# A change to a kernel

A Trainium2 kernel in Tile for eight cores. Each change is traced through the code before it is run; then its result is given, and at the end why.

## The inputs

From the reference program:

~~~python
kernel_name = 'mk_sandwich_d1_jaxref_r8_6a41fa'
~~~

The reference program's inputs, by name, type and shape, before any split over the cores:

~~~text
L0_attn_x: bfloat16 [16, 256, 128]
L0_attn_w_q: bfloat16 [128, 128]
L0_attn_b_q: bfloat16 [128]
L0_attn_w_k: bfloat16 [128, 128]
L0_attn_b_k: bfloat16 [128]
L0_attn_w_v: bfloat16 [128, 128]
L0_attn_b_v: bfloat16 [128]
L0_attn_w_o: bfloat16 [128, 128]
L0_attn_b_o: bfloat16 [128]
L0_ffn_gate_w: bfloat16 [32, 128]
L0_ffn_e_bias: bfloat16 [32]
L0_ffn_up_w: bfloat16 [32, 64, 128]
L0_ffn_down_w: bfloat16 [32, 128, 64]
L0_ffn_shared_up_w: bfloat16 [256, 128]
L0_ffn_shared_down_w: bfloat16 [128, 256]
~~~

## The kernel

This version passes the check below.

~~~python
from concourse import mybir
from concourse.masks import make_identity
AF = mybir.ActivationFunctionType
ALU = mybir.AluOpType
BF = mybir.dt.bfloat16
F32 = mybir.dt.float32
RS8 = 1.0 / (8.0 ** 0.5)
def input_shard_spec():
    return {"L0_attn_x": (("core_a", "core_b", "hbm"), None, None)}
def kernel(tc, ins, outs):
    nc = tc.nc
    out = outs[0]
    with (
        tc.sbuf_pool(name="const", bufs=1) as cp,
        tc.sbuf_pool(name="work", bufs=2) as wp,
        tc.sbuf_pool(name="pts", bufs=4) as pp4,
        tc.psum_pool(name="ps_s", bufs=2) as ps_s,
        tc.psum_pool(name="ps_m", bufs=2) as ps_m,
        tc.psum_pool(name="ps_t", bufs=1) as ps_t,
        tc.psum_pool(name="ps_a", bufs=1) as ps_a,
    ):
        ident = cp.tile([128, 128], BF, name="ident")
        make_identity(nc, ident[:])
        eps = cp.tile([128, 1], F32, name="eps")
        nc.vector.memset(eps[:], 1e-5)
        nc.scalar.preload_act_table_set("natural_log_exp_and_others")
        x = cp.tile([128, 2, 2, 128], BF, name="x")
        nc.sync.dma_start(out=x[:], in_=ins["L0_attn_x"].rearrange("b (p tt) d -> p b tt d", tt=2))
        w4 = cp.tile([128, 4, 128], BF, name="w4")
        nc.scalar.dma_start(out=w4[:, 0, :], in_=ins["L0_attn_w_q"][:, :])
        nc.sync.dma_start(out=w4[:, 1, :], in_=ins["L0_attn_w_k"][:, :])
        brow = cp.tile([1, 2, 128], BF, name="brow")
        bias_pad = cp.tile([1, 2, 128], BF, name="bias_pad")
        nc.scalar.dma_start(out=brow[:, 0, :], in_=ins["L0_attn_b_q"][:].unsqueeze(0))
        nc.sync.dma_start(out=brow[:, 1, :], in_=ins["L0_attn_b_k"][:].unsqueeze(0))
        nc.sync.dma_start(out=w4[:, 2, :], in_=ins["L0_attn_w_v"][:, :])
        nc.gpsimd.dma_start(out=bias_pad[:, 0, :], in_=ins["L0_attn_b_v"][:].unsqueeze(0))
        nc.gpsimd.dma_start(out=bias_pad[:, 1, :], in_=ins["L0_attn_b_o"][:].unsqueeze(0))
        nc.gpsimd.dma_start(out=w4[:, 3, :], in_=ins["L0_attn_w_o"][:, :])
        gate_n = cp.tile([32, 128], BF, name="gate_n")
        nc.gpsimd.dma_start(out=gate_n[:], in_=ins["L0_ffn_gate_w"][:, :])
        ebias = cp.tile([128, 32], BF, name="ebias")
        nc.gpsimd.dma_start(out=ebias[:], in_=ins["L0_ffn_e_bias"][:].partition_broadcast(128))
        sup_n = cp.tile([128, 2, 128], BF, name="sup_n")
        nc.gpsimd.dma_start(out=sup_n[:], in_=ins["L0_ffn_shared_up_w"].rearrange("(c p) d -> p c d", p=128))
        sdn_n = cp.tile([128, 256], BF, name="sdn_n")
        nc.gpsimd.dma_start(out=sdn_n[:], in_=ins["L0_ffn_shared_down_w"][:, :])
        up_n = cp.tile([128, 16, 128], BF, name="up_n")
        dn_n = cp.tile([128, 32, 64], BF, name="dn_n")
        upv = ins["L0_ffn_up_w"].rearrange("(c two) i d -> (two i) c d", two=2)
        dnv = ins["L0_ffn_down_w"].rearrange("e h i -> h e i")
        for k in range(2):
            nc.sync.dma_start(out=up_n[:, 8 * k:8 * k + 8, :], in_=upv[:, 8 * k:8 * k + 8, :])
        for k in range(2):
            nc.sync.dma_start(out=dn_n[:, 16 * k:16 * k + 16, :], in_=dnv[:, 16 * k:16 * k + 16, :])
        onesrow = cp.tile([1, 128], BF, name="onesrow")
        nc.vector.memset(onesrow[:], 1.0)
        mhalf = cp.tile([128, 4], F32, name="mhalf")
        nc.vector.memset(mhalf[:], -0.5)
        WqA = cp.tile([128, 4, 32], BF, name="WqA")
        WqB = cp.tile([128, 4, 32], BF, name="WqB")
        WkA = cp.tile([128, 3, 4, 32], BF, name="WkA")
        WkB = cp.tile([128, 4, 32], BF, name="WkB")
        WvT = cp.tile([128, 128], BF, name="WvT")
        WoT = cp.tile([128, 128], BF, name="WoT")
        for t in (WqA, WqB, WkA, WkB):
            nc.vector.memset(t[:], 0.0)
        brp = cp.tile([1, 6, 4, 32], BF, name="brp")
        nc.vector.memset(brp[:], 0.0)
        for j in range(3):
            nc.vector.memset(brp[:, 2 + j, :, 24 + j:25 + j], 1.0)
        nc.vector.memset(brp[:, 5, :, 8:9], 1.0)
        Va = cp.tile([128, 4, 16, 9], BF, name="Va")
        nc.vector.memset(Va[:, :, :, 8:9], 1.0)
        def rstd_act(mv_var, n, tag):
            l = wp.tile([128, n], F32, name=f"ln_{tag}")
            nc.scalar.activation(out=l[:], in_=mv_var, func=AF.Ln, bias=eps[:], scale=1.0)
            r = wp.tile([128, n], F32, name=f"rs_{tag}")
            nc.scalar.activation(out=r[:], in_=l[:], func=AF.Exp, scale=-0.5)
            return r
        def rstd_pool(mv_var, n, tag):
            ve = wp.tile([128, n], F32, name=f"ve_{tag}")
            nc.vector.tensor_scalar_add(ve[:], mv_var, 1e-5)
            r = wp.tile([128, n], F32, name=f"rs_{tag}")
            nc.gpsimd.tensor_tensor(out=r[:], in0=ve[:], in1=mhalf[:, 0:n], op=ALU.pow)
            return r
        def stats(src_list, tag):
            n = len(src_list)
            mv = wp.tile([128, n, 2], F32, name=f"mv_{tag}")
            for i, s in enumerate(src_list):
                st = wp.tile([128, 6], F32, name=f"st_{tag}")
                nc.vector.bn_stats(out=st[:], in_=s)
                nc.vector.bn_aggr(out=mv[:, i, :], in_=st[:])
            return mv
        def tr_tile():
            return ps_t.tile([128, 8, 128], BF, name="tr")
        xn = cp.tile([128, 4, 128], BF, name="xn")
        xnT = [cp.tile([128, 256], BF, name=f"xnT{b}") for b in range(2)]
        def ln1(b):
            mv = stats([x[:, b, i, :] for i in range(2)], f"l1{b}")
            rstd = rstd_act(mv[:, :, 1], 2, f"l1{b}")
            for i in range(2):
                nc.vector.tensor_scalar(out=xn[:, 2 * b + i, :], in0=x[:, b, i, :], scalar1=mv[:, i, 0:1],
                                        scalar2=rstd[:, i:i + 1], op0=ALU.subtract, op1=ALU.mult)
        def ln1_t(b):
            xt = tr_tile()
            for i in range(2):
                nc.tensor.transpose(xt[:, i, :], xn[:, 2 * b + i, :], ident[:])
            nc.vector.tensor_copy(out=xnT[b][:], in_=xt[:, 0:2, :].rearrange("d i p -> d (i p)"))
        ln1(0)
        nc.vector.tensor_copy(out=brp[:, 0, :, 0:24], in_=brow[:, 0, 0:96].rearrange("o (g y) -> o g y", g=4))
        nc.vector.tensor_copy(out=brp[:, 1, :, 0:8], in_=brow[:, 0, 96:128].rearrange("o (g y) -> o g y", g=4))
        for j in range(3):
            nc.vector.tensor_copy(
                out=brp[:, 2 + j, :, 8 * j:8 * j + 8],
                in_=brow[:, 1, 0:96].rearrange("o (g j y) -> o g j y", g=4, j=3)[:, :, j, :])
        nc.vector.tensor_copy(out=brp[:, 5, :, 0:8], in_=brow[:, 1, 96:128].rearrange("o (g y) -> o g y", g=4))
        wt = ps_m.tile([128, 8, 128], BF, name="mm")
        for i in range(2):
            nc.tensor.transpose(wt[:, i, :], w4[:, i, :], ident[:])
        nc.scalar.activation(out=WqA[:, :, 0:24], in_=wt[:, 0, 0:96].rearrange("d (g y) -> d g y", g=4), func=AF.Copy)
        nc.scalar.activation(out=WqB[:, :, 0:8], in_=wt[:, 0, 96:128].rearrange("d (g y) -> d g y", g=4), func=AF.Copy)
        for j in range(3):
            nc.vector.tensor_copy(
                out=WkA[:, j, :, 8 * j:8 * j + 8],
                in_=wt[:, 1, 0:96].rearrange("d (g j y) -> d g j y", g=4, j=3)[:, :, j, :])
        nc.vector.tensor_copy(out=WkB[:, :, 0:8], in_=wt[:, 1, 96:128].rearrange("d (g y) -> d g y", g=4))
        bc_ps = ps_t.tile([128, 32], F32, name="tr")
        for i in range(6):
            nc.tensor.matmul(out=bc_ps[:, i:i + 1], lhsT=brp[:, i, :, :].rearrange("o g y -> o (g y)"),
                             rhs=onesrow[:, 0:1], start=True, stop=True)
        bcol = cp.tile([128, 6], F32, name="bcol")
        nc.vector.tensor_copy(out=bcol[:], in_=bc_ps[:, 0:6])
        ln1_t(0)
        QK = [[cp.tile([128, 256], BF, name=f"QK{i}_{b}") for i in range(6)] for b in range(2)]
        Wl = (WqA[:], WqB[:], WkA[:, 0], WkA[:, 1], WkA[:, 2], WkB[:])
        def proj(b, engines):
            for n, (i, e) in enumerate(zip((0, 2, 3, 4, 1, 5), engines)):
                pp = (ps_m if n % 2 else ps_t).tile([128, 256], F32, name="mm" if n % 2 else "tr")
                nc.tensor.matmul(out=pp[:], lhsT=Wl[i].rearrange("d g y -> d (g y)"), rhs=xnT[b][:], start=True, stop=True)
                if e == "v":
                    nc.vector.tensor_scalar_add(QK[b][i][:], pp[:], bcol[:, i:i + 1])
                else:
                    nc.scalar.activation(out=QK[b][i][:], in_=pp[:], func=AF.Identity, bias=bcol[:, i:i + 1], scale=1.0)
        def vproj(b):
            vp = ps_m.tile([128, 2, 128], F32, name="mm")
            for i in range(2):
                nc.tensor.matmul(out=vp[:, i, :], lhsT=onesrow[:], rhs=bias_pad[:, 0, :], start=True, stop=False)
                nc.tensor.matmul(out=vp[:, i, :], lhsT=xnT[b][:, 128 * i:128 * i + 128], rhs=WvT[:], start=False, stop=True)
            nc.vector.tensor_copy(out=Va[:, 2 * b:2 * b + 2, :, 0:8], in_=vp[:].rearrange("p i (h y) -> p i h y", h=16))
        def hidx(r, slot):
            return 3 * r + slot if slot < 3 else 12 + r
        o_tiles = {}
        def scores(u):
            b = u // 2
            Qs = (QK[b][0], QK[b][0], QK[b][0], QK[b][1])
            Ks = (QK[b][2], QK[b][3], QK[b][4], QK[b][5])
            pts = []
            for hf in range(2):
                for rp in range(2):
                    sp = ps_s.tile([128, 2, 2, 2, 128], F32, name="sc")
                    for st in range(2):
                        for si in range(2):
                            for ri in range(2):
                                r, slot = 2 * rp + ri, 2 * hf + si
                                nc.tensor.matmul(out=sp[:, ri, si, st, :], lhsT=Ks[slot][32 * r:32 * r + 32, 128 * st:128 * st + 128],
                                                 rhs=Qs[slot][32 * r:32 * r + 32, 128 * (u % 2):128 * (u % 2) + 128], start=True, stop=True)
                    pt = pp4.tile([128, 2, 2, 2, 128], BF, name="pt")
                    nc.scalar.activation(out=pt[:], in_=sp[:], func=AF.Exp, scale=RS8)
                    pts.append((hf, rp, pt))
            return pts
        def av(u, pts):
            b = u // 2
            o_ps = ps_a.tile([128, 16, 9], F32, name="o")
            for hf, rp, pt in pts:
                for ri in range(2):
                    for si in range(2):
                        h = hidx(2 * rp + ri, 2 * hf + si)
                        for st in range(2):
                            nc.tensor.matmul(out=o_ps[:, h, :], lhsT=pt[:, ri, si, st, :], rhs=Va[:, 2 * b + st, h, :],
                                             start=(st == 0), stop=(st == 1))
            return o_ps
        mine = cp.tile([128, 4, 128], BF, name="mine")
        def post(u, o_ps):
            rstd_f = rstd_act if u == 3 else rstd_pool
            rec = wp.tile([128, 16], F32, name="rec")
            nc.vector.reciprocal(rec[:], o_ps[:, :, 8])
            ob = wp.tile([128, 16, 8], BF, name="ob")
            nc.vector.tensor_tensor(out=ob[:], in0=o_ps[:, :, 0:8], in1=rec[:].unsqueeze(2).to_broadcast([128, 16, 8]), op=ALU.mult)
            ot = ps_t.tile([128, 128], BF, name="tr")
            nc.tensor.transpose(ot[:], ob[:].rearrange("p h y -> p (h y)"), ident[:])
            oT = wp.tile([128, 128], BF, name="oT")
            nc.vector.tensor_copy(out=oT[:], in_=ot[:])
            y = ps_t.tile([128, 128], F32, name="tr")
            nc.tensor.matmul(out=y[:], lhsT=onesrow[:], rhs=bias_pad[:, 1, :], start=True, stop=False)
            nc.tensor.matmul(out=y[:], lhsT=oT[:], rhs=WoT[:], start=False, stop=True)
            mv = stats([y[:]], "l2")
            rstd = rstd_f(mv[:, :, 1], 1, "l2")
            w = wp.tile([128, 128], F32, name="w")
            nc.vector.scalar_tensor_tensor(out=w[:], in0=y[:], scalar=rstd[:], in1=x[:, u // 2, u % 2, :], op0=ALU.mult, op1=ALU.add)
            sh = wp.tile([128, 1], F32, name="sh")
            nc.gpsimd.tensor_tensor(out=sh[:], in0=mv[:, :, 0], in1=rstd[:], op=ALU.mult)
            return w, sh
        def ffn(u, w, sh):
            rstd_f = rstd_act if u == 3 else rstd_pool
            mv = stats([w[:]], "l3")
            rstd = rstd_f(mv[:, :, 1], 1, "l3")
            hb = wp.tile([128, 128], BF, name="hb")
            nc.vector.tensor_scalar(out=hb[:], in0=w[:], scalar1=mv[:, 0, 0:1], scalar2=rstd[:], op0=ALU.subtract, op1=ALU.mult)
            ht = ps_t.tile([128, 128], BF, name="tr")
            nc.tensor.transpose(ht[:], hb[:], ident[:])
            hT = wp.tile([128, 128], BF, name="hT")
            nc.vector.tensor_copy(out=hT[:], in_=ht[:])
            lg = ps_t.tile([128, 32], F32, name="tr")
            nc.tensor.matmul(out=lg[:], lhsT=hT[:], rhs=gateT[:], start=True, stop=True)
            ab = wp.tile([128, 32], F32, name="ab")
            nc.scalar.activation(out=ab[:], in_=lg[:], func=AF.Abs)
            ea = wp.tile([128, 32], F32, name="ea")
            nc.scalar.activation(out=ea[:], in_=ab[:], func=AF.Exp, scale=-1.0)
            l0 = wp.tile([128, 32], F32, name="l0")
            nc.scalar.activation(out=l0[:], in_=ea[:], func=AF.Ln, bias=1.0, scale=1.0)
            nl = wp.tile([128, 32], F32, name="nl")
            nc.vector.scalar_tensor_tensor(out=nl[:], in0=lg[:], scalar=0.0, in1=l0[:], op0=ALU.min, op1=ALU.subtract)
            ss = wp.tile([128, 32], F32, name="ss")
            nc.scalar.activation(out=ss[:], in_=nl[:], func=AF.Exp, scale=0.5)
            sg = wp.tile([128, 32], F32, name="sg")
            nc.vector.tensor_tensor(out=sg[:], in0=ss[:], in1=ss[:], op=ALU.mult)
            sc = wp.tile([128, 8, 4], F32, name="scb")
            nc.vector.tensor_tensor(out=sc[:].rearrange("p g k -> p (g k)"), in0=sg[:], in1=ebias[:], op=ALU.add)
            mx = wp.tile([128, 8, 2], F32, name="mx")
            nc.vector.tensor_tensor(out=mx[:], in0=sc[:, :, 0:2], in1=sc[:, :, 2:4], op=ALU.max)
            g3 = wp.tile([128, 8, 3], F32, name="g3")
            nc.vector.tensor_tensor(out=g3[:, :, 1:3], in0=sc[:, :, 0:2], in1=sc[:, :, 2:4], op=ALU.add)
            nc.vector.tensor_tensor(out=g3[:, :, 0], in0=mx[:, :, 0], in1=mx[:, :, 1], op=ALU.add)
            gs = wp.tile([128, 8], F32, name="gs")
            nc.vector.tensor_reduce(out=gs[:], in_=g3[:], axis=mybir.AxisListType.X, op=ALU.max)
            g8 = wp.tile([128, 8], F32, name="g8")
            nc.vector.max(out=g8[:], in_=gs[:])
            mk = wp.tile([128, 32], F32, name="mk")
            nc.vector.scalar_tensor_tensor(out=mk[:].rearrange("p (g k) -> p g k", g=8),
                                           in0=gs[:].unsqueeze(2).to_broadcast([128, 8, 4]), scalar=g8[:, 3:4],
                                           in1=sc[:], op0=ALU.is_ge, op1=ALU.mult)
            t8 = wp.tile([128, 8], F32, name="t8")
            nc.vector.max(out=t8[:], in_=mk[:])
            sC = wp.tile([128, 32], F32, name="sC")
            nc.vector.scalar_tensor_tensor(out=sC[:], in0=mk[:], scalar=t8[:, 5:6], in1=ss[:], op0=ALU.is_ge, op1=ALU.mult)
            shp = ps_m.tile([128, 2, 128], F32, name="mm")
            for c in range(2):
                nc.tensor.matmul(out=shp[:, c, :], lhsT=supT[:, c, :], rhs=hT[:], start=True, stop=True)
            shr = wp.tile([128, 2, 128], BF, name="shr")
            nc.scalar.activation(out=shr[:], in_=shp[:], func=AF.Relu)
            shH = wp.tile([128, 2, 128], BF, name="shH")
            nc.gpsimd.tensor_tensor(out=shH[:], in0=shr[:], in1=shr[:], op=ALU.mult)
            g = wp.tile([128, 4, 512], BF, name="g")
            HT = wp.tile([128, 16, 128], BF, name="HT")
            for k in range(4):
                hp = ps_m.tile([128, 8, 64], F32, name="mm")
                nc.tensor.matmul(out=hp[:].rearrange("p e i -> p (e i)"), lhsT=hT[:],
                                 rhs=upT[:, 4 * k:4 * k + 4, :].rearrange("d c i -> d (c i)"), start=True, stop=True)
                nc.vector.scalar_tensor_tensor(out=g[:, k, :].rearrange("p (e i) -> p e i", e=8), in0=hp[:], scalar=0.0,
                                               in1=sC[:, 8 * k:8 * k + 8].unsqueeze(2).to_broadcast([128, 8, 64]),
                                               op0=ALU.max, op1=ALU.mult)
            wsel = wp.tile([128, 32], F32, name="wsel")
            ws = wp.tile([128, 1], F32, name="ws")
            nc.vector.scalar_tensor_tensor(out=wsel[:], in0=sC[:], scalar=1.0, in1=sC[:], op0=ALU.mult, op1=ALU.mult, accum_out=ws[:])
            wse = wp.tile([128, 1], F32, name="wse")
            nc.vector.tensor_scalar(out=wse[:], in0=ws[:], scalar1=1e-20, scalar2=0.4, op0=ALU.add, op1=ALU.mult)
            rw = wp.tile([128, 1], F32, name="rw")
            nc.vector.reciprocal(rw[:], wse[:])
            for k in range(2):
                t = tr_tile() if k == 0 else ps_m.tile([128, 8, 128], BF, name="mm")
                for c in range(8):
                    cc = 8 * k + c
                    nc.tensor.transpose(t[:, c, :], g[:, cc // 4, 128 * (cc % 4):128 * (cc % 4) + 128], ident[:])
                nc.scalar.activation(out=HT[:, 8 * k:8 * k + 8, :], in_=t[:], func=AF.Square)
            fs = ps_m.tile([128, 128], F32, name="mm")
            for c in range(2):
                nc.tensor.matmul(out=fs[:], lhsT=shH[:, c, :], rhs=sdnT[:, c, :], start=(c == 0), stop=(c == 1))
            fsb = wp.tile([128, 128], F32, name="fsb")
            nc.scalar.activation(out=fsb[:], in_=fs[:], func=AF.Copy)
            f = ps_m.tile([128, 128], F32, name="mm")
            for c in range(16):
                nc.tensor.matmul(out=f[:], lhsT=HT[:, c, :], rhs=dnT[:, c, :], start=(c == 0), stop=(c == 15))
            ft = wp.tile([128, 128], F32, name="ft")
            nc.vector.scalar_tensor_tensor(out=ft[:], in0=f[:], scalar=rw[:], in1=fsb[:], op0=ALU.mult, op1=ALU.add)
            x1 = wp.tile([128, 128], F32, name="x1")
            nc.vector.tensor_scalar(out=x1[:], in0=w[:], scalar1=sh[:], scalar2=None, op0=ALU.subtract)
            mv = stats([ft[:]], "l4")
            rstd = rstd_f(mv[:, :, 1], 1, "l4")
            z = wp.tile([128, 128], F32, name="z4")
            nc.vector.tensor_scalar(out=z[:], in0=ft[:], scalar1=mv[:, 0, 0:1], scalar2=rstd[:], op0=ALU.subtract, op1=ALU.mult)
            nc.vector.tensor_tensor(out=mine[:, u, :], in0=z[:], in1=x1[:], op=ALU.add)
        proj(0, "vavava")
        p0 = scores(0)
        wt2 = tr_tile()
        nc.tensor.transpose(wt2[:, 0, :], w4[:, 2, :], ident[:])
        nc.vector.tensor_copy(out=WvT[:], in_=wt2[:, 0, :])
        vproj(0)
        o0 = av(0, p0)
        ln1(1)
        ln1_t(1)
        proj(1, "vvvvvv")
        vproj(1)
        wt2 = tr_tile()
        nc.tensor.transpose(wt2[:, 0, :], w4[:, 3, :], ident[:])
        nc.vector.tensor_copy(out=WoT[:], in_=wt2[:, 0, :])
        upT = cp.tile([128, 16, 128], BF, name="upT")
        dnT = cp.tile([128, 16, 128], BF, name="dnT")
        supT = cp.tile([128, 2, 128], BF, name="supT")
        sdnT = cp.tile([128, 2, 128], BF, name="sdnT")
        gateT = cp.tile([128, 32], BF, name="gateT")
        t = tr_tile()
        for c in range(2):
            nc.tensor.transpose(t[:, c, :], sup_n[:, c, :], ident[:])
            nc.tensor.transpose(t[:, 2 + c, :], sdn_n[:, 128 * c:128 * c + 128], ident[:])
        nc.tensor.transpose(t[:, 4, 0:32], gate_n[:], ident[0:32, 0:32])
        nc.vector.tensor_copy(out=gateT[:], in_=t[:, 4, 0:32])
        nc.vector.tensor_copy(out=supT[:], in_=t[:, 0:2, :])
        nc.vector.tensor_copy(out=sdnT[:], in_=t[:, 2:4, :])
        for src, dst in ((up_n[:], upT), (dn_n[:].rearrange("h (c two) i -> h c (two i)", two=2), dnT)):
            for k in range(2):
                t = tr_tile()
                for c in range(8):
                    nc.tensor.transpose(t[:, c, :], src[:, 8 * k + c, :], ident[:])
                nc.vector.tensor_copy(out=dst[:, 8 * k:8 * k + 8, :], in_=t[:])
        w = post(0, o0)
        for u in range(4):
            ffn(u, *w)
            if u < 3:
                w = post(u + 1, av(u + 1, scores(u + 1)))
        every = cp.tile([128, 8, 512], BF, name="every")
        with tc.collective(replica_groups=[list(range(8))], shared_outs=[every[:]], sems=1) as cc:
            (recv,) = cc.sems
            inc = cc.remote_dma_broadcast_einops(every[:], mine[:].rearrange("p u d -> p (u d)"), remote_sem=recv, repeat="R p f -> S p R f")
            cc.wait_inc(recv, inc, acquire=[every[:]])
        for b in range(2):
            (nc.sync if b else nc.scalar).dma_start(out=out.rearrange("(r b) (p tt) d -> b p r (tt d)", b=2, tt=2)[b],
                              in_=every[:, :, 256 * b:256 * b + 256])
~~~

## The check

Each version is built for the chip and then run in the instruction-level simulator with its race detector on. The run must end, and the outputs must be finite and agree with the reference within bounds. A version can fail by a data race, a semaphore race, a deadlock, NaN or inf, wrong values, a read of memory that it has not written, or a refusal by the build. The simulator fills memory that was never written with NaN and refuses most reads of bytes that still belong to an earlier tile. Tile gives a tile its slot at its first write; tiles of one tag take their slots in the order in which the code first writes them, while other ready work may be reordered; a deadlock over slots is found when the kernel is built.

## Change 1, to the kernel above

~~~diff
--- before.py
+++ after.py
@@ -1,3 +1,4 @@
+import heapq
 from concourse import mybir
 from concourse.masks import make_identity
 AF = mybir.ActivationFunctionType
@@ -15,8 +16,7 @@
         tc.sbuf_pool(name="work", bufs=2) as wp,
         tc.sbuf_pool(name="pts", bufs=4) as pp4,
         tc.psum_pool(name="ps_s", bufs=2) as ps_s,
-        tc.psum_pool(name="ps_m", bufs=2) as ps_m,
-        tc.psum_pool(name="ps_t", bufs=1) as ps_t,
+        tc.psum_pool(name="ps_m", bufs=3) as ps_m,
         tc.psum_pool(name="ps_a", bufs=1) as ps_a,
     ):
         ident = cp.tile([128, 128], BF, name="ident")
@@ -55,8 +55,6 @@
             nc.sync.dma_start(out=dn_n[:, 16 * k:16 * k + 16, :], in_=dnv[:, 16 * k:16 * k + 16, :])
         onesrow = cp.tile([1, 128], BF, name="onesrow")
         nc.vector.memset(onesrow[:], 1.0)
-        mhalf = cp.tile([128, 4], F32, name="mhalf")
-        nc.vector.memset(mhalf[:], -0.5)
         WqA = cp.tile([128, 4, 32], BF, name="WqA")
         WqB = cp.tile([128, 4, 32], BF, name="WqB")
         WkA = cp.tile([128, 3, 4, 32], BF, name="WkA")
@@ -79,10 +77,8 @@
             nc.scalar.activation(out=r[:], in_=l[:], func=AF.Exp, scale=-0.5)
             return r
         def rstd_pool(mv_var, n, tag):
-            ve = wp.tile([128, n], F32, name=f"ve_{tag}")
-            nc.vector.tensor_scalar_add(ve[:], mv_var, 1e-5)
             r = wp.tile([128, n], F32, name=f"rs_{tag}")
-            nc.gpsimd.tensor_tensor(out=r[:], in0=ve[:], in1=mhalf[:, 0:n], op=ALU.pow)
+            nc.gpsimd.tensor_scalar(out=r[:], in0=mv_var, scalar1=1e-5, scalar2=-0.5, op0=ALU.add, op1=ALU.pow)
             return r
         def stats(src_list, tag):
             n = len(src_list)
@@ -93,7 +89,7 @@
                 nc.vector.bn_aggr(out=mv[:, i, :], in_=st[:])
             return mv
         def tr_tile():
-            return ps_t.tile([128, 8, 128], BF, name="tr")
+            return ps_m.tile([128, 8, 128], BF, name="mm")
         xn = cp.tile([128, 4, 128], BF, name="xn")
         xnT = [cp.tile([128, 256], BF, name=f"xnT{b}") for b in range(2)]
         def ln1(b):
@@ -125,7 +121,7 @@
                 out=WkA[:, j, :, 8 * j:8 * j + 8],
                 in_=wt[:, 1, 0:96].rearrange("d (g j y) -> d g j y", g=4, j=3)[:, :, j, :])
         nc.vector.tensor_copy(out=WkB[:, :, 0:8], in_=wt[:, 1, 96:128].rearrange("d (g y) -> d g y", g=4))
-        bc_ps = ps_t.tile([128, 32], F32, name="tr")
+        bc_ps = ps_m.tile([128, 32], F32, name="mm")
         for i in range(6):
             nc.tensor.matmul(out=bc_ps[:, i:i + 1], lhsT=brp[:, i, :, :].rearrange("o g y -> o (g y)"),
                              rhs=onesrow[:, 0:1], start=True, stop=True)
@@ -136,12 +132,13 @@
         Wl = (WqA[:], WqB[:], WkA[:, 0], WkA[:, 1], WkA[:, 2], WkB[:])
         def proj(b, engines):
             for n, (i, e) in enumerate(zip((0, 2, 3, 4, 1, 5), engines)):
-                pp = (ps_m if n % 2 else ps_t).tile([128, 256], F32, name="mm" if n % 2 else "tr")
+                pp = ps_m.tile([128, 256], F32, name="mm")
                 nc.tensor.matmul(out=pp[:], lhsT=Wl[i].rearrange("d g y -> d (g y)"), rhs=xnT[b][:], start=True, stop=True)
                 if e == "v":
                     nc.vector.tensor_scalar_add(QK[b][i][:], pp[:], bcol[:, i:i + 1])
                 else:
                     nc.scalar.activation(out=QK[b][i][:], in_=pp[:], func=AF.Identity, bias=bcol[:, i:i + 1], scale=1.0)
+                yield
         def vproj(b):
             vp = ps_m.tile([128, 2, 128], F32, name="mm")
             for i in range(2):
@@ -150,12 +147,21 @@
             nc.vector.tensor_copy(out=Va[:, 2 * b:2 * b + 2, :, 0:8], in_=vp[:].rearrange("p i (h y) -> p i h y", h=16))
         def hidx(r, slot):
             return 3 * r + slot if slot < 3 else 12 + r
-        o_tiles = {}
-        def scores(u):
+        out_o = {}
+        def attention(u):
             b = u // 2
             Qs = (QK[b][0], QK[b][0], QK[b][0], QK[b][1])
             Ks = (QK[b][2], QK[b][3], QK[b][4], QK[b][5])
-            pts = []
+            o_ps = ps_a.tile([128, 16, 9], F32, name="o")
+            out_o[u] = o_ps
+            pend = None
+            def av(hf, rp, pt):
+                for ri in range(2):
+                    for si in range(2):
+                        h = hidx(2 * rp + ri, 2 * hf + si)
+                        for st in range(2):
+                            nc.tensor.matmul(out=o_ps[:, h, :], lhsT=pt[:, ri, si, st, :], rhs=Va[:, 2 * b + st, h, :],
+                                             start=(st == 0), stop=(st == 1))
             for hf in range(2):
                 for rp in range(2):
                     sp = ps_s.tile([128, 2, 2, 2, 128], F32, name="sc")
@@ -167,90 +173,115 @@
                                                  rhs=Qs[slot][32 * r:32 * r + 32, 128 * (u % 2):128 * (u % 2) + 128], start=True, stop=True)
                     pt = pp4.tile([128, 2, 2, 2, 128], BF, name="pt")
                     nc.scalar.activation(out=pt[:], in_=sp[:], func=AF.Exp, scale=RS8)
-                    pts.append((hf, rp, pt))
-            return pts
-        def av(u, pts):
-            b = u // 2
-            o_ps = ps_a.tile([128, 16, 9], F32, name="o")
-            for hf, rp, pt in pts:
-                for ri in range(2):
-                    for si in range(2):
-                        h = hidx(2 * rp + ri, 2 * hf + si)
-                        for st in range(2):
-                            nc.tensor.matmul(out=o_ps[:, h, :], lhsT=pt[:, ri, si, st, :], rhs=Va[:, 2 * b + st, h, :],
-                                             start=(st == 0), stop=(st == 1))
-            return o_ps
+                    if pend:
+                        av(*pend)
+                    pend = (hf, rp, pt)
+                    yield 1.0
+            yield 0.9
+            av(*pend)
         mine = cp.tile([128, 4, 128], BF, name="mine")
-        def post(u, o_ps):
-            rstd_f = rstd_act if u == 3 else rstd_pool
+        def chain(u):
+            o_ps = out_o[u]
+            rstd_f = rstd_act if u >= 2 else rstd_pool
             rec = wp.tile([128, 16], F32, name="rec")
             nc.vector.reciprocal(rec[:], o_ps[:, :, 8])
+            yield 0.2
             ob = wp.tile([128, 16, 8], BF, name="ob")
             nc.vector.tensor_tensor(out=ob[:], in0=o_ps[:, :, 0:8], in1=rec[:].unsqueeze(2).to_broadcast([128, 16, 8]), op=ALU.mult)
-            ot = ps_t.tile([128, 128], BF, name="tr")
+            yield 0.2
+            ot = ps_m.tile([128, 128], BF, name="mm")
             nc.tensor.transpose(ot[:], ob[:].rearrange("p h y -> p (h y)"), ident[:])
+            yield 0.2
             oT = wp.tile([128, 128], BF, name="oT")
             nc.vector.tensor_copy(out=oT[:], in_=ot[:])
-            y = ps_t.tile([128, 128], F32, name="tr")
+            yield 0.2
+            y = ps_m.tile([128, 128], F32, name="mm")
             nc.tensor.matmul(out=y[:], lhsT=onesrow[:], rhs=bias_pad[:, 1, :], start=True, stop=False)
+            yield 0.2
             nc.tensor.matmul(out=y[:], lhsT=oT[:], rhs=WoT[:], start=False, stop=True)
+            yield 0.2
             mv = stats([y[:]], "l2")
+            yield 0.2
             rstd = rstd_f(mv[:, :, 1], 1, "l2")
+            yield 0.2
             w = wp.tile([128, 128], F32, name="w")
             nc.vector.scalar_tensor_tensor(out=w[:], in0=y[:], scalar=rstd[:], in1=x[:, u // 2, u % 2, :], op0=ALU.mult, op1=ALU.add)
+            yield 0.2
             sh = wp.tile([128, 1], F32, name="sh")
             nc.gpsimd.tensor_tensor(out=sh[:], in0=mv[:, :, 0], in1=rstd[:], op=ALU.mult)
-            return w, sh
-        def ffn(u, w, sh):
-            rstd_f = rstd_act if u == 3 else rstd_pool
+            yield 0.2
             mv = stats([w[:]], "l3")
+            yield 0.2
             rstd = rstd_f(mv[:, :, 1], 1, "l3")
+            yield 0.2
             hb = wp.tile([128, 128], BF, name="hb")
             nc.vector.tensor_scalar(out=hb[:], in0=w[:], scalar1=mv[:, 0, 0:1], scalar2=rstd[:], op0=ALU.subtract, op1=ALU.mult)
-            ht = ps_t.tile([128, 128], BF, name="tr")
+            yield 0.2
+            ht = ps_m.tile([128, 128], BF, name="mm")
             nc.tensor.transpose(ht[:], hb[:], ident[:])
+            yield 0.2
             hT = wp.tile([128, 128], BF, name="hT")
             nc.vector.tensor_copy(out=hT[:], in_=ht[:])
-            lg = ps_t.tile([128, 32], F32, name="tr")
+            yield 0.2
+            lg = ps_m.tile([128, 32], F32, name="mm")
             nc.tensor.matmul(out=lg[:], lhsT=hT[:], rhs=gateT[:], start=True, stop=True)
+            yield 0.2
             ab = wp.tile([128, 32], F32, name="ab")
             nc.scalar.activation(out=ab[:], in_=lg[:], func=AF.Abs)
+            yield 0.2
             ea = wp.tile([128, 32], F32, name="ea")
             nc.scalar.activation(out=ea[:], in_=ab[:], func=AF.Exp, scale=-1.0)
+            yield 0.2
             l0 = wp.tile([128, 32], F32, name="l0")
             nc.scalar.activation(out=l0[:], in_=ea[:], func=AF.Ln, bias=1.0, scale=1.0)
+            yield 0.2
             nl = wp.tile([128, 32], F32, name="nl")
             nc.vector.scalar_tensor_tensor(out=nl[:], in0=lg[:], scalar=0.0, in1=l0[:], op0=ALU.min, op1=ALU.subtract)
+            yield 0.2
             ss = wp.tile([128, 32], F32, name="ss")
             nc.scalar.activation(out=ss[:], in_=nl[:], func=AF.Exp, scale=0.5)
+            yield 0.2
             sg = wp.tile([128, 32], F32, name="sg")
             nc.vector.tensor_tensor(out=sg[:], in0=ss[:], in1=ss[:], op=ALU.mult)
+            yield 0.2
             sc = wp.tile([128, 8, 4], F32, name="scb")
             nc.vector.tensor_tensor(out=sc[:].rearrange("p g k -> p (g k)"), in0=sg[:], in1=ebias[:], op=ALU.add)
+            yield 0.2
             mx = wp.tile([128, 8, 2], F32, name="mx")
             nc.vector.tensor_tensor(out=mx[:], in0=sc[:, :, 0:2], in1=sc[:, :, 2:4], op=ALU.max)
+            yield 0.2
             g3 = wp.tile([128, 8, 3], F32, name="g3")
             nc.vector.tensor_tensor(out=g3[:, :, 1:3], in0=sc[:, :, 0:2], in1=sc[:, :, 2:4], op=ALU.add)
+            yield 0.2
             nc.vector.tensor_tensor(out=g3[:, :, 0], in0=mx[:, :, 0], in1=mx[:, :, 1], op=ALU.add)
+            yield 0.2
             gs = wp.tile([128, 8], F32, name="gs")
             nc.vector.tensor_reduce(out=gs[:], in_=g3[:], axis=mybir.AxisListType.X, op=ALU.max)
+            yield 0.2
             g8 = wp.tile([128, 8], F32, name="g8")
             nc.vector.max(out=g8[:], in_=gs[:])
+            yield 0.2
             mk = wp.tile([128, 32], F32, name="mk")
             nc.vector.scalar_tensor_tensor(out=mk[:].rearrange("p (g k) -> p g k", g=8),
                                            in0=gs[:].unsqueeze(2).to_broadcast([128, 8, 4]), scalar=g8[:, 3:4],
                                            in1=sc[:], op0=ALU.is_ge, op1=ALU.mult)
+            yield 0.2
             t8 = wp.tile([128, 8], F32, name="t8")
             nc.vector.max(out=t8[:], in_=mk[:])
+            yield 0.2
             sC = wp.tile([128, 32], F32, name="sC")
             nc.vector.scalar_tensor_tensor(out=sC[:], in0=mk[:], scalar=t8[:, 5:6], in1=ss[:], op0=ALU.is_ge, op1=ALU.mult)
+            yield 0.2
             shp = ps_m.tile([128, 2, 128], F32, name="mm")
             for c in range(2):
                 nc.tensor.matmul(out=shp[:, c, :], lhsT=supT[:, c, :], rhs=hT[:], start=True, stop=True)
+            yield 0.2
             shr = wp.tile([128, 2, 128], BF, name="shr")
             nc.scalar.activation(out=shr[:], in_=shp[:], func=AF.Relu)
+            yield 0.2
             shH = wp.tile([128, 2, 128], BF, name="shH")
             nc.gpsimd.tensor_tensor(out=shH[:], in0=shr[:], in1=shr[:], op=ALU.mult)
+            yield 0.2
             g = wp.tile([128, 4, 512], BF, name="g")
             HT = wp.tile([128, 16, 128], BF, name="HT")
             for k in range(4):
@@ -260,74 +291,105 @@
                 nc.vector.scalar_tensor_tensor(out=g[:, k, :].rearrange("p (e i) -> p e i", e=8), in0=hp[:], scalar=0.0,
                                                in1=sC[:, 8 * k:8 * k + 8].unsqueeze(2).to_broadcast([128, 8, 64]),
                                                op0=ALU.max, op1=ALU.mult)
+                yield 0.5
+            yield 0.2
             wsel = wp.tile([128, 32], F32, name="wsel")
             ws = wp.tile([128, 1], F32, name="ws")
             nc.vector.scalar_tensor_tensor(out=wsel[:], in0=sC[:], scalar=1.0, in1=sC[:], op0=ALU.mult, op1=ALU.mult, accum_out=ws[:])
+            yield 0.2
             wse = wp.tile([128, 1], F32, name="wse")
             nc.vector.tensor_scalar(out=wse[:], in0=ws[:], scalar1=1e-20, scalar2=0.4, op0=ALU.add, op1=ALU.mult)
+            yield 0.2
             rw = wp.tile([128, 1], F32, name="rw")
             nc.vector.reciprocal(rw[:], wse[:])
+            yield 0.2
             for k in range(2):
-                t = tr_tile() if k == 0 else ps_m.tile([128, 8, 128], BF, name="mm")
+                t = tr_tile()
                 for c in range(8):
                     cc = 8 * k + c
                     nc.tensor.transpose(t[:, c, :], g[:, cc // 4, 128 * (cc % 4):128 * (cc % 4) + 128], ident[:])
                 nc.scalar.activation(out=HT[:, 8 * k:8 * k + 8, :], in_=t[:], func=AF.Square)
+                yield 0.5
+            yield 0.2
             fs = ps_m.tile([128, 128], F32, name="mm")
             for c in range(2):
                 nc.tensor.matmul(out=fs[:], lhsT=shH[:, c, :], rhs=sdnT[:, c, :], start=(c == 0), stop=(c == 1))
+            yield 0.2
             fsb = wp.tile([128, 128], F32, name="fsb")
             nc.scalar.activation(out=fsb[:], in_=fs[:], func=AF.Copy)
+            yield 0.2
             f = ps_m.tile([128, 128], F32, name="mm")
             for c in range(16):
                 nc.tensor.matmul(out=f[:], lhsT=HT[:, c, :], rhs=dnT[:, c, :], start=(c == 0), stop=(c == 15))
+            yield 0.2
             ft = wp.tile([128, 128], F32, name="ft")
             nc.vector.scalar_tensor_tensor(out=ft[:], in0=f[:], scalar=rw[:], in1=fsb[:], op0=ALU.mult, op1=ALU.add)
+            yield 0.2
             x1 = wp.tile([128, 128], F32, name="x1")
             nc.vector.tensor_scalar(out=x1[:], in0=w[:], scalar1=sh[:], scalar2=None, op0=ALU.subtract)
+            yield 0.2
             mv = stats([ft[:]], "l4")
+            yield 0.2
             rstd = rstd_f(mv[:, :, 1], 1, "l4")
+            yield 0.2
             z = wp.tile([128, 128], F32, name="z4")
             nc.vector.tensor_scalar(out=z[:], in0=ft[:], scalar1=mv[:, 0, 0:1], scalar2=rstd[:], op0=ALU.subtract, op1=ALU.mult)
+            yield 0.2
             nc.vector.tensor_tensor(out=mine[:, u, :], in0=z[:], in1=x1[:], op=ALU.add)
-        proj(0, "vavava")
-        p0 = scores(0)
-        wt2 = tr_tile()
-        nc.tensor.transpose(wt2[:, 0, :], w4[:, 2, :], ident[:])
-        nc.vector.tensor_copy(out=WvT[:], in_=wt2[:, 0, :])
-        vproj(0)
-        o0 = av(0, p0)
-        ln1(1)
-        ln1_t(1)
-        proj(1, "vvvvvv")
-        vproj(1)
-        wt2 = tr_tile()
-        nc.tensor.transpose(wt2[:, 0, :], w4[:, 3, :], ident[:])
-        nc.vector.tensor_copy(out=WoT[:], in_=wt2[:, 0, :])
         upT = cp.tile([128, 16, 128], BF, name="upT")
         dnT = cp.tile([128, 16, 128], BF, name="dnT")
         supT = cp.tile([128, 2, 128], BF, name="supT")
         sdnT = cp.tile([128, 2, 128], BF, name="sdnT")
         gateT = cp.tile([128, 32], BF, name="gateT")
-        t = tr_tile()
-        for c in range(2):
-            nc.tensor.transpose(t[:, c, :], sup_n[:, c, :], ident[:])
-            nc.tensor.transpose(t[:, 2 + c, :], sdn_n[:, 128 * c:128 * c + 128], ident[:])
-        nc.tensor.transpose(t[:, 4, 0:32], gate_n[:], ident[0:32, 0:32])
-        nc.vector.tensor_copy(out=gateT[:], in_=t[:, 4, 0:32])
-        nc.vector.tensor_copy(out=supT[:], in_=t[:, 0:2, :])
-        nc.vector.tensor_copy(out=sdnT[:], in_=t[:, 2:4, :])
-        for src, dst in ((up_n[:], upT), (dn_n[:].rearrange("h (c two) i -> h c (two i)", two=2), dnT)):
-            for k in range(2):
-                t = tr_tile()
-                for c in range(8):
-                    nc.tensor.transpose(t[:, c, :], src[:, 8 * k + c, :], ident[:])
-                nc.vector.tensor_copy(out=dst[:, 8 * k:8 * k + 8, :], in_=t[:])
-        w = post(0, o0)
-        for u in range(4):
-            ffn(u, *w)
-            if u < 3:
-                w = post(u + 1, av(u + 1, scores(u + 1)))
+        def weights_a():
+            wt2 = tr_tile()
+            nc.tensor.transpose(wt2[:, 0, :], w4[:, 2, :], ident[:])
+            nc.vector.tensor_copy(out=WvT[:], in_=wt2[:, 0, :])
+            yield 0.3
+            vproj(0)
+            yield 0.6
+            ln1(1)
+            yield 0.6
+            ln1_t(1)
+            yield 0.6
+            for _ in proj(1, "vvvvvv"):
+                yield 0.4
+            vproj(1)
+            yield 0.4
+        def weights_b():
+            wt2 = tr_tile()
+            nc.tensor.transpose(wt2[:, 0, :], w4[:, 3, :], ident[:])
+            nc.vector.tensor_copy(out=WoT[:], in_=wt2[:, 0, :])
+            yield 0.3
+            t = tr_tile()
+            for c in range(2):
+                nc.tensor.transpose(t[:, c, :], sup_n[:, c, :], ident[:])
+                nc.tensor.transpose(t[:, 2 + c, :], sdn_n[:, 128 * c:128 * c + 128], ident[:])
+            nc.tensor.transpose(t[:, 4, 0:32], gate_n[:], ident[0:32, 0:32])
+            nc.vector.tensor_copy(out=gateT[:], in_=t[:, 4, 0:32])
+            nc.vector.tensor_copy(out=supT[:], in_=t[:, 0:2, :])
+            nc.vector.tensor_copy(out=sdnT[:], in_=t[:, 2:4, :])
+            yield 1.0
+            for src, dst in ((up_n[:], upT), (dn_n[:].rearrange("h (c two) i -> h c (two i)", two=2), dnT)):
+                for k in range(2):
+                    t = tr_tile()
+                    for c in range(8):
+                        nc.tensor.transpose(t[:, c, :], src[:, 8 * k + c, :], ident[:])
+                    nc.vector.tensor_copy(out=dst[:, 8 * k:8 * k + 8, :], in_=t[:])
+                    yield 1.5
+        def units(u):
+            yield from attention(u)
+            yield 0.5
+            yield from chain(u)
+        for _ in proj(0, "vavava"):
+            pass
+        heap = [(1.0, 0, weights_a()), (6.0, 1, weights_b())] + [(4.0 * u, 2 + u, units(u)) for u in range(4)]
+        heapq.heapify(heap)
+        while heap:
+            t_, n_, g_ = heapq.heappop(heap)
+            dt = next(g_, None)
+            if dt is not None:
+                heapq.heappush(heap, (t_ + dt, n_, g_))
         every = cp.tile([128, 8, 512], BF, name="every")
         with tc.collective(replica_groups=[list(range(8))], shared_outs=[every[:]], sems=1) as cc:
             (recv,) = cc.sems
~~~

### Trace

1. The diff, in order.
- `import heapq`.
- Pools: `ps_t` goes away and `ps_m` becomes `bufs=3`. All "tr" tiles become "mm" tiles.
- `mhalf` goes away. `rstd_pool` becomes one `nc.gpsimd.tensor_scalar` with add and pow.
- `proj` becomes a generator with a `yield` after each of its six tiles.
- `scores` and `av` merge into `attention(u)`. It defers each `av` by one trip and touches tags "sc", "pt" and "o", and reads `Va`.
- `post` and `ffn` merge into `chain(u)`, with yields. Act `rstd` is used for `u >= 2`.
- Weight preparation, `vproj`, `ln1(1)` and `proj(1)` move into `weights_a` and `weights_b`.
- A heap of (time, index, generator) sets the order in which the code is traced.

2. PSUM space. An "sc" tile is 2·2·2·128·4 = 4096 B, two banks, and two buffers make 4 banks. "mm" has at most 8·128·2 = 2048 B or 512 fp32, one bank, times 3. "o" is 16·9·4 = 576 B, padded to one bank. The total is 4 + 3 + 1 = 8 banks, which is exactly what the chip has. This fits.

3. Is the new Pool operation legal? `nc.gpsimd.tensor_scalar(out=r[:], in0=mv_var, ...)` reads `mv[:, :, 1]`, an SBUF fp32 tile, and writes SBUF fp32. No PSUM operand appears, and the Trainium skill (GPSIMD page) bars PSUM for this engine. Pow was already used there through `tensor_tensor`. The arithmetic (var + 1e-5)^-0.5 is unchanged. `mhalf` has no remaining reader.

4. Names. `units` reads `out_o[u]` inside `chain(u)`, which begins after `attention(u)` has set it. `upT`, `gateT` and the rest are created before any generator runs. `proj(0, "vavava")` is exhausted by the `for ... pass` loop, so QK[0] is written before the heap starts.

5. Heap by hand, first trips. The heap starts with (1.0, 0, weights_a), (6.0, 1, weights_b), (0.0, 2), (4.0, 3), (8.0, 4) and (12.0, 5).
- Pop (0.0, 2): `attention(0)`, hf=0, rp=0. It emits the scores and exp, `pend` is None, then `pend = (0, 0, pt)` and `yield 1.0` pushes (1.0, 2).
- Pop (1.0, 0), since index 0 wins the tie: `weights_a` writes only `WvT`, then `yield 0.3` pushes (1.3, 0).
- Pop (1.0, 2): hf=0, rp=1. Scores and exp are emitted, then `if pend: av(*pend)`.

6. What does that first `av` read? Its matmul uses `rhs=Va[:, 2 * b + st, h, :]` with b=0, st 0 and 1, and h = 0, 1, 3, 4 from `hidx`. All nine columns of each head are read.
The writers of `Va` traced so far: `nc.vector.memset(Va[:, :, :, 8:9], 1.0)` covers column 8 alone. Columns 0:8 of rows 0 and 1 come only from the last line of `vproj(0)`, `out=Va[:, 2 * b:2 * b + 2, :, 0:8]`.

7. When is `vproj(0)` traced? It follows `yield 0.3` in `weights_a`, so it is popped at (1.3, 0), after the pop at (1.0, 2). Could Tile restore the intended order? Dependencies come from access history in traced order. The earlier `av` matmuls therefore see no writer of columns 0:8, and the later copy becomes a write after read that waits for them. Reordering of ready work cannot lift the copy above a recorded reader. In the old code `vproj(0)` stood before `o0 = av(0, p0)`. The change loses that order on every schedule.

8. What lies in those bytes? `Va` is the only tile of its tag in the "const" pool, so no earlier tile of its tag owned them, and nothing wrote them. They hold the simulator's NaN fill. The eight matmuls of this first `av` (2·2·2) consume them, and heads 0, 1, 3 and 4 of `o` would be NaN. The first event is the read of unwritten memory; the NaN is its consequence.

9. Are later `av` calls affected? At t=2.0 the second call runs after 1.3, so `Va[:, 0:2]` is written. Unit 1 first calls `av` at 5.0. Unit 2 needs `Va[:, 2:4]` and QK[1]: `weights_a` emits ln1(1) at 1.9, ln1_t at 2.5, proj(1) from 3.1 to about 5.1 and vproj(1) near 5.5, all before 8.0. Only the first call is early.

10. Does chain(0) meet its weights? It starts at 4.9 + 0.5 = 5.4. `WoT` is read at about 6.4 and written at 6.0. `gateT` is read at about 8.4 and written at 6.3. `upT` is read from about 12.2 and written at 7.3 and 8.8. `dnT` is written at 10.3 and 11.8 and read after 16. These are in order.

11. Would a slot deadlock at the build come sooner? Unit 1's "o" is first written at 5.0, while chain(0) reads unit 0's "o" at 5.4 and 5.6. With one slot, the matmuls of unit 1 wait for `rec` and `ob`. Those two need only unit 0's `av` (last at 4.9) and free work slots, and nothing of unit 1. No cycle forms, provided the ready DVE work may go ahead, which the stated rule allows.

12. The "w" tag has two slots. chain(2) writes `w` near 15.0, while chain(0) last reads its own `w` in `x1` near 17. chain(2)'s `ht` (about 16.0) comes before chain(0)'s `fs` in the "mm" order, so a cycle needs `x1` to depend on `fs`. It does not: `x1` reads only `w` and `sh`. It can go ahead and free the slot. chain(3) against chain(1) has the same shape. No deadlock is shown.

13. Weighing. The early `av` at heap time 1.0 is certain and independent of schedule. The deadlock suspicions closed on the operands. The forecast is that the build succeeds and the simulation stops on the matmul reading never-written columns 0:8 of `Va`.

Verdict before the run: it reads memory that it has not written, or goes out of bounds (chance of passing: 4 in 100).

### Result

The version was refused by the build.

~~~text
AssertionError: tensor_scalar on nc.gpsimd: op0=add and op1=pow must each be one of bypass, add, subtract, mult, max, min, is_equal, is_gt, is_ge, is_le, is_lt, the Pool engine's TENSOR_SCALAR op set (neuron-cc: NCC_IXCG966 "Instruction engine check failed (Pool)"; a bit-vector op pair is a Vector-engine-only form there, NCC_IBIR766). not_equal and the bit-vector ops run on nc.vector.tensor_scalar; divide, pow, mod and abs_max on neither engine's tensor_scalar
~~~

## Trying a fix

The build names `tensor_scalar` on `nc.gpsimd` with op0=add, op1=pow; pow is outside the Pool set it lists. The only such call is the line that change 1 put in `rstd_pool`, first traced by chain(0) for "l2". Its message excludes pow from Vector's `tensor_scalar` too, so a change of engine would not help. The parent's form passed: Vector adds 1e-5 into `ve`, then Pool raises it to `mhalf` by `tensor_tensor`. A repair can restore that pair and the removed `mhalf`. No other `nc.gpsimd.tensor_scalar` is printed. The refusal also hid the separate fault of steps 6 to 8: `av` at heap time 1.0 precedes `vproj(0)` at 1.3. Starting `weights_a` at 0.5 puts `vproj(0)` at 0.8 and keeps the interleaving.

~~~diff
--- before.py
+++ after.py
@@ -56,4 +56,6 @@
         onesrow = cp.tile([1, 128], BF, name="onesrow")
         nc.vector.memset(onesrow[:], 1.0)
+        mhalf = cp.tile([128, 4], F32, name="mhalf")
+        nc.vector.memset(mhalf[:], -0.5)
         WqA = cp.tile([128, 4, 32], BF, name="WqA")
         WqB = cp.tile([128, 4, 32], BF, name="WqB")
@@ -79,5 +81,7 @@
         def rstd_pool(mv_var, n, tag):
             r = wp.tile([128, n], F32, name=f"rs_{tag}")
-            nc.gpsimd.tensor_scalar(out=r[:], in0=mv_var, scalar1=1e-5, scalar2=-0.5, op0=ALU.add, op1=ALU.pow)
+            ve = wp.tile([128, n], F32, name=f"ve_{tag}")
+            nc.vector.tensor_scalar_add(ve[:], mv_var, 1e-5)
+            nc.gpsimd.tensor_tensor(out=r[:], in0=ve[:], in1=mhalf[:, 0:n], op=ALU.pow)
             return r
         def stats(src_list, tag):
@@ -384,5 +388,5 @@
         for _ in proj(0, "vavava"):
             pass
-        heap = [(1.0, 0, weights_a()), (6.0, 1, weights_b())] + [(4.0 * u, 2 + u, units(u)) for u in range(4)]
+        heap = [(0.5, 0, weights_a()), (6.0, 1, weights_b())] + [(4.0 * u, 2 + u, units(u)) for u in range(4)]
         heapq.heapify(heap)
         while heap:
~~~

The operation pair is the one that the passing parent used, and `Va` columns 0:8 of rows 0 and 1 now have their writer before the first `av`. PSUM stays at eight banks; SBUF gains only small tiles. The remaining risk is a slot deadlock: chain(2) writes `w` and `sh` before chain(0) has traced `x1`, with two slots each. `x1` needs neither "mm" nor those new tiles, so it should go ahead. A pass is likelier than not. Chance of passing: 77 in 100.

The patched version passed the check.

The pass confirms that the restored pair is accepted and that no slot deadlock over `w` or `sh` exists in this version; it was not run on a chip. The patch cures the refusal and gives up only the fused Pool instruction. The heap hunk was not tested alone, so the run does not prove that it was needed. Dropping `yield 0.3` in `weights_a` would also trace `vproj(0)` before the first `av`.

## Why change 1 failed

The rule comes from the message: each op of a Pool `tensor_scalar` is checked against that instruction's own set, so `op1` alone fails here. Before the change, `pow` stood in Pool's `tensor_tensor`, with the exponent in `mhalf`, a different instruction; the passing kernel shows that the build accepts that form.

On a chip. The build refuses this version, so no program exists and nothing reaches a chip.

The trace in hindsight. Step 3 went wrong. It says "Pow was already used there through `tensor_tensor`" and takes that as cover for `tensor_scalar`. It checked engine, memory and dtype, but not whether this op is allowed in this instruction. The printed diff showed the doubt: one line swaps the instruction kind while keeping `ALU.pow`, and the old code had built a `mhalf` tile for a constant exponent. Step 3 should have left the point open.

Step 13 therefore wrongly forecast that "the build succeeds". Its early read of `Va` recounts correctly, but the build stopped before it could show, and the patched version no longer has that order, so no run showed it. The heap times in steps 9, 10 and 12 also recount correctly. The pass of the patched version bears out the finding of no slot deadlock in steps 11 and 12, with `weights_a` started half a unit earlier.

To carry over. When a change moves an operation into another kind of instruction, here a Vector add and a Pool `pow` into one Pool `tensor_scalar`, check each op, here `op0` and `op1`, against the set that the new instruction allows on its engine. A `pow` that passed in Pool's `tensor_tensor` says nothing about `tensor_scalar`.
